# A change to a kernel

A Trainium2 kernel in raw Bass. Each change is traced through the code before it is run; then its result is given, and at the end why.

## The inputs

From the reference program:

~~~python
kernel_name = 'mk_sandwich_d1_jaxref_r8_56838a'
_drawn_inputs = setup_inputs
def setup_inputs(seed: int=0):
    np.random.seed(seed)
    _w = jnp.asarray
    def _L0_attn_setup():
        import jax, jax.numpy as jnp
        import numpy as np
        key = jax.random.key(seed)
        k1, k2, k3 = jax.random.split(key, 3)
        N, S, D = (8, 256, 128)
        x = jax.random.normal(k1, (N, S, D), dtype=jnp.float32)
        std = np.sqrt(2.0 / D).astype(np.float32)
        w_lhs = jax.random.normal(k2, (1, 1, D), dtype=jnp.float32) * std
        w_rhs = jax.random.normal(k3, (1, 1, D), dtype=jnp.float32) * std
        return {'x': x, 'w_lhs': w_lhs, 'w_rhs': w_rhs}
    _L0_attn_in = _L0_attn_setup()
    def _L0_ffn_setup():
        import jax, jax.numpy as jnp
        import numpy as np
        D_IN, D_HID = (128, 512)
        def _ternary(key, shape):
            return jax.random.randint(key, shape, -1, 2).astype(jnp.float32)
        def _tlin(x, w, s):
            return jnp.einsum('bsi,oi->bso', x, w) * s
        key = jax.random.key(seed)
        ks = jax.random.split(key, 12)
        inv = lambda fan: 1.0 / np.sqrt(fan).astype(np.float32)
        return {'x': jax.random.normal(ks[0], (4, 256, D_IN), dtype=jnp.float32), 'w1_w': _ternary(ks[1], (D_HID, D_IN)), 'w1_s': jax.random.uniform(ks[2], (D_HID,), dtype=jnp.float32) * inv(D_IN), 'w2_w': _ternary(ks[3], (D_HID, D_IN)), 'w2_s': jax.random.uniform(ks[4], (D_HID,), dtype=jnp.float32) * inv(D_IN), 'h1_w': _ternary(ks[5], (D_HID, D_HID)), 'h1_s': jax.random.uniform(ks[6], (D_HID,), dtype=jnp.float32) * inv(D_HID), 'h2_w': _ternary(ks[7], (D_HID, D_HID)), 'h2_s': jax.random.uniform(ks[8], (D_HID,), dtype=jnp.float32) * inv(D_HID), 'w3_w': _ternary(ks[9], (D_IN, D_HID)), 'w3_s': jax.random.uniform(ks[10], (D_IN,), dtype=jnp.float32) * inv(D_HID)}
    _L0_ffn_in = _L0_ffn_setup()
    _d = {'L0_attn_x': _L0_attn_in['x'], 'L0_attn_w_lhs': _L0_attn_in['w_lhs'], 'L0_attn_w_rhs': _L0_attn_in['w_rhs'], 'L0_ffn_w1_w': _L0_ffn_in['w1_w'], 'L0_ffn_w1_s': _L0_ffn_in['w1_s'], 'L0_ffn_w2_w': _L0_ffn_in['w2_w'], 'L0_ffn_w2_s': _L0_ffn_in['w2_s'], 'L0_ffn_h1_w': _L0_ffn_in['h1_w'], 'L0_ffn_h1_s': _L0_ffn_in['h1_s'], 'L0_ffn_h2_w': _L0_ffn_in['h2_w'], 'L0_ffn_h2_s': _L0_ffn_in['h2_s'], 'L0_ffn_w3_w': _L0_ffn_in['w3_w'], 'L0_ffn_w3_s': _L0_ffn_in['w3_s']}
    _x0 = _d['L0_attn_x']
    _d['L0_attn_x'] = jax.random.normal(jax.random.fold_in(jax.random.key(seed), 1), (16, 512, 128), dtype=_x0.dtype)
    del _x0
    return _d
def setup_inputs(seed=0):
    import zlib
    import numpy as np
    out = dict(_drawn_inputs(seed))
    spreads = {}
    factors = {}
    for name, (base, spread) in spreads.items():
        noise = np.random.default_rng([zlib.crc32(name.encode()), seed]).standard_normal(out[name].shape)
        drawn = base * np.exp(spread * noise) if base else spread * noise
        out[name] = jnp.asarray(drawn.astype(out[name].dtype))
    for name, factor in factors.items():
        out[name] = (out[name] * factor).astype(out[name].dtype)
    return out
~~~

## The kernel

This version passes the check below. Parts that the changes do not touch are left out, as marked.

~~~python
from contextlib import ExitStack
import concourse.bass as bass
from concourse import mybir
def sandwich_kernel(
    nc: bass.Bass,
    x_dram: bass.AP,
    weights_dram: bass.AP,
    columns_dram: bass.AP,
    out_dram: bass.AP,
):
    f32, f32r, f16, i32 = mybir.dt.float32, mybir.dt.float32r, mybir.dt.float16, mybir.dt.int32
    ALU = mybir.AluOpType
    ACT = mybir.ActivationFunctionType
    AX = mybir.AxisListType
    N, S, D = x_dram.shape
    P = 128
    T = S // P
    K = (columns_dram.shape[1] - 3) // 4
    H = K * P
    W = weights_dram.shape[1]
    EPS = 1e-5
    W1, W2, W3 = 0, H, 2 * H
    H1, H2 = 3 * H, 3 * H + K * H
    S1, S2, SH1, SH2, S3, WL, WR = 0, K, 2 * K, 3 * K, 4 * K, 4 * K + 1, 4 * K + 2
    with ExitStack() as ctx:
        def sb(name, shape, dt):
            return ctx.enter_context(nc.sbuf_tensor(name, shape, dt))
        def ps(name):
            return ctx.enter_context(nc.psum_tensor(name, [P, S], f32))
        def sem(name):
            return ctx.enter_context(nc.semaphore(name))
        ident = sb("ident", [P, P], f32)
        ones = sb("ones", [P, P], f32)
        minus_half = sb("minus_half", [P, T], f32)
        columns = sb("columns", [P, 4 * K + 3], f32)
        neg_wlr = sb("neg_wlr", [P, 1], f32)
# ... lines 37 to 51 stand in the diff
        y_out = sb("y_out", [P, T, D], f32)
        xT_hi = sb("xT_hi", [P, S], f32r)
        xT_lo = sb("xT_lo", [P, S], f32r)
        aT_hi = sb("aT_hi", [P, S], f32r)
        aT_lo = sb("aT_lo", [P, S], f32r)
        x2T_hi = sb("x2T_hi", [P, S], f32r)
        x2T_lo = sb("x2T_lo", [P, S], f32r)
        yT = sb("yT", [P, S], f32)
        neg_max = sb("neg_max", [P, T], f32)
        row_sum = sb("row_sum", [P, T], f32)
        exps = sb("exps", [P, T, S], f32)
        eT_hi = sb("eT_hi", [P, 2, T, P], f16)
# ... lines 64 to 80 stand in the diff
        lo_counted, lo_summed, lo_known = sem("lo_counted"), sem("lo_summed"), sem("lo_known")
        neg_wlr_ready = sem("neg_wlr_ready")
        xT_turned, x2T_turned, y_turned = sem("xT_turned"), sem("x2T_turned"), sem("y_turned")
        scores_done, eT_turned, pv_done = sem("scores_done"), sem("eT_turned"), sem("pv_done")
        gated_mm, h1_mm, h2_mm = sem("gated_mm"), sem("h1_mm"), sem("h2_mm")
        w3_mm = sem("w3_mm")
        xT_hi_ready = sem("xT_hi_ready")
        exp_done, eT_hi_ready = sem("exp_done"), sem("eT_hi_ready")
        gate_ready, gelu1_done, gelu2_done = sem("gate_ready"), sem("gelu1_done"), sem("gelu2_done")
        yT_ready, x2T_hi_ready = sem("yT_ready"), sem("x2T_hi_ready")
        max_ready, eT_lo_ready = sem("max_ready"), sem("eT_lo_ready")
        gated_done = sem("gated_done")
        hA_lo_ready, hB_lo_ready, hC_lo_ready = (sem(f"h{c}_lo_ready") for c in "ABC")
# ... lines 94 to 103 stand in the diff
            def __init__(self, name):
                self.stats = sb(f"{name}_stats", [P, T, 6], f32)
                self.mean_var = sb(f"{name}_mean_var", [P, T, 2], f32)
                self.var_eps = sb(f"{name}_var_eps", [P, T], f32)
                self.rstd = sb(f"{name}_rstd", [P, T], f32)
                self.scaled_mean = sb(f"{name}_scaled_mean", [P, T], f32)
                self.shift = sb(f"{name}_shift", [P, T], f32)
                self.stats_done = sem(f"{name}_stats_done")
                self.mean_var_done = sem(f"{name}_mean_var_done")
                self.chain = sem(f"{name}_chain")
        ln_x, ln_att, ln_x1, ln_y = Norm("ln_x"), Norm("ln_att"), Norm("ln_x1"), Norm("ln_y")
        rs_squared = sb("rs_squared", [P, T], f32)
        rs_eps = sb("rs_eps", [P, T], f32)
# ... lines 117 to 123 stand in the diff
                eng.sem_inc(waits_apart, 1)
# ... lines 125 to 152 stand in the diff
            def matmuls(out, pairs):
                for n, (lhs, rhs) in enumerate(pairs):
                    mm = nc.tensor.matmul(out, lhs, rhs, start=(n == 0), stop=(n == len(pairs) - 1))
                return mm
            def turn(bank, src, done):
                for t in range(T):
                    mm = nc.tensor.transpose(bank[:, t * P:(t + 1) * P], src[:, t * P:(t + 1) * P], ident[:, :])
# ... lines 160 to 184 stand in the diff
                    hi, lo = eT_hi[:, j % 2, t, :], eT_lo[:, j % 2, t, :]
                    pairs += [(hi, xn_hi[:, t, :]), (hi, xn_lo[:, t, :]), (lo, xn_hi[:, t, :])]
# ... lines 187 to 193 stand in the diff
                return pairs + ([(w_lo[:, w], hi)] if general else [])
            def gated(general, b, m):
# ... lines 196 to 291 stand in the diff
                steps(pe, make_step(False))
        @block.scalar
        def _(act):
# ... lines 295 to 302 stand in the diff
                nc.scalar.activation(exps[:, j, :], score_bank[j % 2][:, :], ACT.Exp, bias=neg_max[:, j:j + 1],
                                     scale=-1.0, accum_out=row_sum[:, j:j + 1]).then_inc(exp_done, 1)
            def split_e(b, j):
                wait(act, eT_turned, T, b, j + 1)
                wait(act, pv_done, T, b, j - 1)
                nc.scalar.copy(eT_hi[:, j % 2, :, :].rearrange("p t s -> p (t s)"), eT_bank[:, :]).then_inc(eT_hi_ready, 1)
            def silu(b, m):
                wait(act, gated_mm, K, b, m + 1)
# ... lines 311 to 365 stand in the diff
            op.then_inc(norm.stats_done, 1)
            wait(nc.vector, norm.stats_done, 1, b, 1, apart=True)
            for t in range(T):
                op = nc.vector.bn_aggr(norm.mean_var[:, t, :], norm.stats[:, t, :])
            op.then_inc(norm.mean_var_done, 1)
        @block.vector
        def _(dve):
            def minus(out, a, b):
                return nc.vector.tensor_tensor(out, a, b, ALU.subtract)
            def row_max(b, j):
                wait(dve, scores_done, T, b, j + 1)
                nc.vector.tensor_reduce(neg_max[:, j:j + 1], score_bank[j % 2][:, :], AX.X, ALU.min).then_inc(max_ready, 1)
            def split_e(b, j):
                wait(dve, eT_hi_ready, T, b, j + 1)
# ... lines 380 to 398 stand in the diff
            def split_xn(b):
                wait(dve, xn_hi_ready, 1, b, 1)
# ... lines 401 to 408 stand in the diff
                for t in range(T):
# ... lines 410 to 491 stand in the diff
                mean, var = norm.mean_var[:, :, 0], norm.mean_var[:, :, 1]
                wait(pool, norm.mean_var_done, 1, b, 1, apart=True)
                if eps is None:
                    nc.gpsimd.tensor_scalar(norm.var_eps[:, :], var, EPS, 1.0, ALU.add, ALU.mult).then_inc(norm.chain, 1)
                else:
                    nc.gpsimd.tensor_tensor(norm.var_eps[:, :], var, eps, ALU.add).then_inc(norm.chain, 1)
                wait(pool, norm.chain, 4, b, 1)
                nc.gpsimd.tensor_tensor(norm.rstd[:, :], norm.var_eps[:, :], minus_half[:, :], ALU.pow).then_inc(norm.chain, 1)
                wait(pool, norm.chain, 4, b, 2)
                nc.gpsimd.tensor_tensor(norm.scaled_mean[:, :], mean, norm.rstd[:, :], ALU.mult).then_inc(norm.chain, 1)
                wait(pool, norm.chain, 4, b, 3, apart=True)
                nc.gpsimd.tensor_scalar(norm.shift[:, :], norm.scaled_mean[:, :], -1.0, 1.0, ALU.mult, ALU.mult).then_inc(norm.chain, 1)
                wait(pool, norm.chain, 4, b, 4, apart=True)
            def shifted(norm, src, out, done):
                for t in range(T):
                    op = nc.gpsimd.tensor_scalar(out[:, t, :], src[:, t, :], 1.0, norm.shift[:, t:t + 1], ALU.mult, ALU.add)
                op.then_inc(done, 1)
            def normalized(norm, src, out, done):
                for t in range(T):
                    op = nc.gpsimd.tensor_scalar(out[:, t, :], src[:, t, :], norm.rstd[:, t:t + 1],
                                                 norm.shift[:, t:t + 1], ALU.mult, ALU.add)
                op.then_inc(done, 1)
            def prepare(b):
                rstd(ln_x, b)
# ... lines 516 to 568 stand in the diff
            pool.wait_ge(consts_zeroed, 2)
# ... lines 570 to 576 stand in the diff
    import concourse.bacc as bacc
    from concourse.bass_utils import run_bass_kernel_spmd
    def tiles(w):
        w = np.asarray(w)
        return w.T.reshape(-1, 128, w.shape[0]).transpose(1, 0, 2).reshape(128, -1)
    def column(s):
        return np.asarray(s).reshape(-1, 128).T
    arrays = {
        "x_dram": np.ascontiguousarray(L0_attn_x),
        "weights_dram": np.concatenate(
            [tiles(w) for w in (L0_ffn_w1_w, L0_ffn_w2_w, L0_ffn_w3_w, L0_ffn_h1_w, L0_ffn_h2_w)], axis=1),
# ... lines 588 to 593 left out
    shape = arrays["x_dram"].shape
    args.append(nc.dram_tensor("out_dram", shape, mybir.dt.float32, kind="ExternalOutput").ap())
    sandwich_kernel(nc, *args)
    r = run_bass_kernel_spmd(nc, [arrays], core_ids=[0])
    return r.results[0]["out_dram"]
~~~

## The check

Each version is built for the chip and then run in the instruction-level simulator with its race detector on. The run must end, and the outputs must be finite and agree with the reference within bounds. A version can fail by a data race, a semaphore race, a deadlock, NaN or inf, wrong values, a read of memory that it has not written, or a refusal by the build. The simulator fills memory that was never written with NaN and refuses most reads of bytes that still belong to an earlier tile. The race detector takes semaphore waits and drains, with what follows from them, as order. Queue order serves between TensorE's matmuls and transposes, except in the row-tile case below; on another engine it does not order a compute instruction's write after an earlier compute instruction's read, whatever the distance. It also counts as data races, when nothing orders them, two engines on one PSUM bank and 32-partition quadrant, reads included; two matmuls from different row tiles of one tiling mode into one bank and quadrant; and two Pool instructions in which different Q7 cores both read or both write the same 16 partitions, the cores being counted from each operand's start partition. A wait on an engine's compute instruction covers its earlier compute instructions. Most reads of SBUF or PSUM bytes last written under another tensor's name are refused, padding included.

## Change 1, to the kernel above

~~~diff
--- before.py
+++ after.py
@@ -37,15 +37,16 @@
         w_raw = sb("w_raw", [P, W], f32)
         w_hi = sb("w_hi", [P, W], f32r)
         w_lo = sb("w_lo", [P, W], f32r)
-        lo_mask = sb("lo_mask", [P, W], f32)
         lo_count = sb("lo_count", [P, 2], f32)
         lo_total = sb("lo_total", [P, 2], f32)
         x_in = sb("x_in", [P, T, D], f32)
+        x_res = sb("x_res", [P, T, D], f32)
         xn = sb("xn", [P, T, D], f32)
         xn_hi = sb("xn_hi", [P, T, D], f16)
         xn_lo = sb("xn_lo", [P, T, D], f16)
         x1 = sb("x1", [P, T, D], f32)
-        x1_kept = sb("x1_kept", [P, T, D], f32)
+        x1_all = sb("x1_all", [P, N, T * D], f32)
+        x1_tail = sb("x1_tail", [P, T, D], f32)
         x2n = sb("x2n", [P, T, D], f32)
         att_base = sb("att_base", [P, T, D], f32)
         ffn_base = sb("ffn_base", [P, T, D], f32)
@@ -64,17 +65,22 @@
         eT_lo = sb("eT_lo", [P, 2, T, P], f16)
         gate = sb("gate", [P, 2, S], f32)
         h_full = sb("h_full", [P, K, S], f32)
-        hA_hi, hB_hi, hC_hi = (sb(f"h{c}_hi", [P, K, S], f32r) for c in "ABC")
-        hA_lo, hB_lo, hC_lo = (sb(f"h{c}_lo", [P, K, S], f32r) for c in "ABC")
+        hA_hi, hB_hi = (sb(f"h{c}_hi", [P, K, S], f32r) for c in "AB")
+        hA_lo, hB_lo = (sb(f"h{c}_lo", [P, K, S], f32r) for c in "AB")
+        hC_hi, hC_lo = hA_hi, hA_lo
         hid_bank = [ps(f"hid_bank{m}") for m in range(4)]
         score_bank = [ps(f"score_bank{m}") for m in range(2)]
         eT_bank = ps("eT_bank")
         mix_bank = ps("mix_bank")
-        y_bank = score_bank[1]
+        w3_bank = x2T_bank = eT_bank
+        xT_bank = score_bank[0]
+        y_bank = mix_bank
         x_loaded = sem("x_loaded")
+        x_res_loaded = sem("x_res_loaded")
         w_loaded = sem("w_loaded")
         columns_loaded = sem("columns_loaded")
         out_stored = sem("out_stored")
+        x1_saved, x1_tail_loaded = sem("x1_saved"), sem("x1_tail_loaded")
         consts_zeroed = sem("consts_zeroed")
         consts_ready = sem("consts_ready")
         w_hi_ready, w_lo_ready = sem("w_hi_ready"), sem("w_lo_ready")
@@ -94,10 +100,9 @@
         xT_lo_ready = sem("xT_lo_ready")
         x2T_lo_ready, xn_lo_ready = sem("x2T_lo_ready"), sem("xn_lo_ready")
         x1_ready, y_ready = sem("x1_ready"), sem("y_ready")
-        hA_hi_ready, hB_hi_ready, hC_hi_ready = (sem(f"h{c}_hi_ready") for c in "ABC")
+        hA_hi_ready = sem("hA_hi_ready")
         xn_ready, xn_hi_ready, x2n_ready = sem("xn_ready"), sem("xn_hi_ready"), sem("x2n_ready")
         att_base_ready, ffn_base_ready = sem("att_base_ready"), sem("ffn_base_ready")
-        x1_kept_ready = sem("x1_kept_ready")
         rs_chain = sem("rs_chain")
         waits_apart = sem("waits_apart")
         class Norm:
@@ -117,7 +122,7 @@
         def wait(eng, semaphore, per, b, count, apart=False):
             if isinstance(b, int):
                 if per * b + count > 0:
-                    eng.wait_ge(semaphore, per * b + count)
+                    eng.wait_ge(semaphore, min(per * b + count, per * N))
                 return
             eng.wait_ge(semaphore, b * per + count)
             if apart:
@@ -125,28 +130,43 @@
         def x_view(dram, b):
             return dram[b, :, :].rearrange("(p t) d -> p t d", t=T)
         block = ctx.enter_context(nc.Block())
-        def steps(eng, step):
-            step(0, True, False, True)
-            step(1, True, True, True)
-            with eng.Fori(2, N - 1) as i:
-                step(i, True, True, True)
-            step(N - 1, True, True, False)
-            step(N, False, True, False)
+        class Stages:
+            def __init__(self, i, full=False):
+                def batch(b):
+                    return b if full or 0 <= b < N else None
+                self.prep, self.att, self.mid, self.ffn, self.tail = (batch(i + d) for d in (1, 0, -1, -2, -3))
+        def steps(eng, step, first=2):
+            for i in range(first, 4):
+                step(Stages(i))
+            with eng.Fori(4, N - 1) as i:
+                step(Stages(i, full=True))
+            for i in range(N - 1, N + 3):
+                step(Stages(i))
         @block.sync
         def _(sp):
             def load_x(b):
-                wait(sp, att_base_ready, 1, b, 0)
+                wait(sp, xn_ready, 1, b, 0)
                 sp.dma_start(x_in[:, :, :], x_view(x_dram, b)).then_inc(x_loaded, 16)
-            def step(i, att, ffn, prep):
-                if prep:
-                    load_x(i + 1)
-                if ffn:
-                    wait(sp, y_ready, 1, i - 1, 1)
-                    sp.dma_start(x_view(out_dram, i - 1), y_out[:, :, :]).then_inc(out_stored, 16)
+            def step(st):
+                if st.prep is not None:
+                    load_x(st.prep)
+                if st.att is not None:
+                    wait(sp, att_base_ready, 1, st.att, 0)
+                    sp.dma_start(x_res[:, :, :], x_view(x_dram, st.att)).then_inc(x_res_loaded, 16)
+                if st.mid is not None:
+                    wait(sp, x1_ready, 1, st.mid, 1)
+                    sp.dma_start(x1_all[:, st.mid, :], x1[:, :, :].rearrange("p t d -> p (t d)")).then_inc(x1_saved, 16)
+                if st.tail is not None:
+                    g = st.tail
+                    wait(sp, x1_saved, 16, g, 16)
+                    wait(sp, ffn_base_ready, 1, g, 0)
+                    sp.dma_start(x1_tail[:, :, :].rearrange("p t d -> p (t d)"), x1_all[:, g, :]).then_inc(x1_tail_loaded, 16)
+                    wait(sp, y_ready, 1, g, 1)
+                    sp.dma_start(x_view(out_dram, g), y_out[:, :, :]).then_inc(out_stored, 16)
             load_x(0)
             sp.dma_start(columns[:, :], columns_dram).then_inc(columns_loaded, 16)
             sp.dma_start(w_raw[:, :], weights_dram).then_inc(w_loaded, 16)
-            steps(sp, step)
+            steps(sp, step, first=0)
             sp.wait_ge(out_stored, 16 * N)
         @block.tensor
         def _(pe):
@@ -160,25 +180,27 @@
                 mm.then_inc(done, 1)
             def turn_x(b):
                 wait(pe, xn_ready, 1, b, 1)
-                wait(pe, x2T_lo_ready, 1, b, 0)
-                turn(mix_bank, xn[:, :, :].rearrange("p t d -> p (t d)"), xT_turned)
+                wait(pe, exp_done, T, b, -1)
+                turn(xT_bank, xn[:, :, :].rearrange("p t d -> p (t d)"), xT_turned)
             def scores(b, j):
                 if j == 0:
                     wait(pe, xT_lo_ready, 2, b, 2)
                 wait(pe, exp_done, T, b, j - 1)
-                if j == 1:
-                    wait(pe, y_ready, 1, b, -1)
                 rows = slice(j * P, (j + 1) * P)
                 matmuls(score_bank[j % 2][:, :], [
                     (aT_hi[:, rows], xT_hi[:, :]), (aT_hi[:, rows], xT_lo[:, :]), (aT_lo[:, rows], xT_hi[:, :]),
                 ]).then_inc(scores_done, 1)
             def turn_e(b, j):
                 wait(pe, exp_done, T, b, j + 1)
+                if j == 0:
+                    wait(pe, x2T_lo_ready, 1, b, 0)
                 wait(pe, eT_lo_ready, T, b, j)
                 turn(eT_bank, exps[:, j, :], eT_turned)
             def pv(b, j):
                 if j == 0:
                     wait(pe, xn_lo_ready, 1, b, 1)
+                    wait(pe, y_ready, 1, b, -2)
+                    wait(pe, x1_ready, 1, b, 0)
                 wait(pe, eT_lo_ready, T, b, j + 1)
                 pairs = []
                 for t in range(T):
@@ -187,7 +209,8 @@
                 matmuls(mix_bank[:, j * P:(j + 1) * P], pairs).then_inc(pv_done, 1)
             def turn_x2(b):
                 wait(pe, x2n_ready, 1, b, 1)
-                turn(mix_bank, x2n[:, :, :].rearrange("p t d -> p (t d)"), x2T_turned)
+                wait(pe, yT_ready, 1, b, -1)
+                turn(x2T_bank, x2n[:, :, :].rearrange("p t d -> p (t d)"), x2T_turned)
             def products(general, col, hi, lo):
                 w = slice(col, col + P)
                 pairs = [(w_hi[:, w], hi), (w_hi[:, w], lo)]
@@ -196,96 +219,115 @@
                 if m == 0:
                     wait(pe, x2T_lo_ready, 1, b, 1)
                 if m < 2:
-                    wait(pe, yT_ready, 1, b, 0)
+                    wait(pe, gelu2_done, K, b, 2 * m + 2 - K)
                 else:
                     wait(pe, gated_done, K, b, m - 1)
                 for bank, w in ((hid_bank[2 * (m % 2)], W1), (hid_bank[2 * (m % 2) + 1], W2)):
                     mm = matmuls(bank[:, :], products(general, w + m * P, x2T_hi[:, :], x2T_lo[:, :]))
                 mm.then_inc(gated_mm, 1)
-            def hidden(general, b, pair, w, hi, lo, lo_ready, bank_read, done):
-                tiles = (2 * pair, 2 * pair + 1)
-                for ks in (range(K - 1), (K - 1,)):
-                    for m in tiles:
-                        for k in ks:
-                            if pair == 0 and m == 0:
-                                wait(pe, lo_ready, K, b, k + 1)
-                            if k == 0:
-                                bank_read(m)
-                            pairs = products(general, w + k * H + m * P, hi[:, k, :], lo[:, k, :])
-                            for n, (lhs, rhs) in enumerate(pairs):
-                                mm = nc.tensor.matmul(hid_bank[m][:, :], lhs, rhs, start=(k == 0 and n == 0),
-                                                      stop=(k == K - 1 and n == len(pairs) - 1))
-                        if k == K - 1:
-                            mm.then_inc(done, 1)
-            def layer1(general, b, pair):
-                hidden(general, b, pair, H1, hA_hi, hA_lo, hA_lo_ready,
+            def hidden(general, b, tiles, ks, w, hi, lo, lo_ready, bank_read, done):
+                for m in tiles:
+                    if 0 in ks:
+                        bank_read(m)
+                    for k in ks:
+                        if m == 0:
+                            wait(pe, lo_ready, K, b, k + 1)
+                        pairs = products(general, w + k * H + m * P, hi[:, k, :], lo[:, k, :])
+                        for n, (lhs, rhs) in enumerate(pairs):
+                            mm = nc.tensor.matmul(hid_bank[m][:, :], lhs, rhs, start=(k == 0 and n == 0),
+                                                  stop=(k == K - 1 and n == len(pairs) - 1))
+                    if K - 1 in ks:
+                        mm.then_inc(done, 1)
+            def layer1(general, b, tiles, ks):
+                hidden(general, b, tiles, ks, H1, hA_hi, hA_lo, hA_lo_ready,
                        lambda m: wait(pe, gated_done, K, b, 3 + m // 2), h1_mm)
-            def layer2(general, b, pair):
-                hidden(general, b, pair, H2, hB_hi, hB_lo, hB_lo_ready,
+            def layer2(general, b, tiles, ks):
+                hidden(general, b, tiles, ks, H2, hB_hi, hB_lo, hB_lo_ready,
                        lambda m: wait(pe, gelu1_done, K, b, m + 1), h2_mm)
-            def layer3(general, b):
-                wait(pe, gelu2_done, K, b, 1)
-                for k in range(K):
+            def layer3(general, b, ks):
+                if 0 in ks:
+                    wait(pe, eT_lo_ready, T, b, 3 * T)
+                for k in ks:
                     wait(pe, hC_lo_ready, K, b, k + 1)
                     pairs = products(general, W3 + k * P, hC_hi[:, k, :], hC_lo[:, k, :])
                     for n, (lhs, rhs) in enumerate(pairs):
-                        mm = nc.tensor.matmul(hid_bank[0][:, :], lhs, rhs, start=(k == 0 and n == 0),
+                        mm = nc.tensor.matmul(w3_bank[:, :], lhs, rhs, start=(k == 0 and n == 0),
                                               stop=(k == K - 1 and n == len(pairs) - 1))
-                mm.then_inc(w3_mm, 1)
+                if K - 1 in ks:
+                    mm.then_inc(w3_mm, 1)
             def turn_y(b):
                 wait(pe, yT_ready, 1, b, 1)
+                wait(pe, x1_ready, 1, b, 3)
                 turn(y_bank, yT, y_turned)
             def make_step(general):
-                def step(i, att, ffn, prep):
-                    f = i - 1
-                    if ffn:
+                def step(st):
+                    a, f, g = st.att, st.ffn, st.tail
+                    if f is not None:
                         gated(general, f, 0)
-                    if att:
-                        scores(i, 0)
-                        scores(i, 1)
-                    if ffn:
+                    if g is not None:
+                        layer3(general, g, (0, 1))
+                    if f is not None:
                         gated(general, f, 1)
-                    if att:
-                        scores(i, 2)
-                        scores(i, 3)
-                        turn_e(i, 0)
-                    if ffn:
+                    if g is not None:
+                        layer3(general, g, (2, 3))
+                    if a is not None:
+                        scores(a, 0)
+                        scores(a, 1)
+                    if f is not None:
                         gated(general, f, 2)
-                    if att:
-                        turn_e(i, 1)
-                    if ffn:
                         gated(general, f, 3)
-                    if att:
-                        pv(i, 0)
-                        turn_e(i, 2)
-                        pv(i, 1)
-                    if ffn:
-                        layer1(general, f, 0)
-                    if att:
-                        turn_e(i, 3)
-                        pv(i, 2)
-                    if ffn:
-                        layer1(general, f, 1)
-                    if att:
-                        pv(i, 3)
-                    if ffn:
-                        layer2(general, f, 0)
-                        layer2(general, f, 1)
-                    if att:
-                        turn_x2(i)
-                    if ffn:
-                        layer3(general, f)
-                    if prep:
-                        turn_x(i + 1)
-                    if ffn:
-                        turn_y(f)
+                    if g is not None:
+                        turn_y(g)
+                    if f is not None:
+                        layer1(general, f, (0, 1), (0, 1))
+                        layer1(general, f, (0, 1), (2,))
+                    if st.mid is not None:
+                        turn_x2(st.mid)
+                    if a is not None:
+                        scores(a, 2)
+                        scores(a, 3)
+                    if f is not None:
+                        layer1(general, f, (0, 1), (3,))
+                    if a is not None:
+                        turn_e(a, 0)
+                    if f is not None:
+                        layer1(general, f, (2,), range(K))
+                    if a is not None:
+                        turn_e(a, 1)
+                    if f is not None:
+                        layer1(general, f, (3,), range(K))
+                    if a is not None:
+                        pv(a, 0)
+                    if f is not None:
+                        layer2(general, f, (0, 1), (0, 1))
+                    if a is not None:
+                        turn_e(a, 2)
+                        pv(a, 1)
+                    if f is not None:
+                        layer2(general, f, (0, 1), (2,))
+                        layer2(general, f, (0, 1), (3,))
+                    if a is not None:
+                        turn_e(a, 3)
+                        pv(a, 2)
+                    if st.prep is not None:
+                        turn_x(st.prep)
+                    if f is not None:
+                        layer2(general, f, (2,), range(K))
+                    if a is not None:
+                        pv(a, 3)
+                    if f is not None:
+                        layer2(general, f, (3,), range(K))
                 return step
             pe.wait_ge(consts_ready, 2)
             turn_x(0)
+            common = make_step(False)
+            common(Stages(0))
             pe.wait_ge(lo_counted, 2)
-            nc.tensor.matmul(score_bank[0][:, 0:2], ones[:, :], lo_count[:, :], start=True, stop=True).then_inc(lo_summed, 1)
+            pe.wait_ge(eT_lo_ready, T)
+            nc.tensor.matmul(eT_bank[:, 0:2], ones[:, :], lo_count[:, :], start=True, stop=True).then_inc(lo_summed, 1)
             pe.wait_ge(lo_known, 1)
             any_lo = pe.value_load(lo_total[0:1, 0:1].bitcast(i32))
+            common(Stages(1))
             with pe.If(any_lo != 0):
                 steps(pe, make_step(True))
             with pe.Else():
@@ -295,8 +337,8 @@
             def split_x(b):
                 wait(act, xT_turned, 1, b, 1)
                 wait(act, scores_done, T, b, 0)
-                nc.scalar.copy(xT_hi[:, :], mix_bank[:, :]).then_inc(xT_hi_ready, 1)
-                nc.scalar.mul(aT_hi[:, :], mix_bank[:, :], neg_wlr[:, 0:1]).then_inc(xT_hi_ready, 1)
+                nc.scalar.copy(xT_hi[:, :], xT_bank[:, :]).then_inc(xT_hi_ready, 1)
+                nc.scalar.mul(aT_hi[:, :], xT_bank[:, :], neg_wlr[:, 0:1]).then_inc(xT_hi_ready, 1)
             def softmax(b, j):
                 wait(act, max_ready, T, b, j + 1)
                 wait(act, eT_turned, T, b, j + 1 - T)
@@ -311,55 +353,68 @@
                 wait(act, gated_done, K, b, m - 1)
                 nc.scalar.activation(gate[:, m % 2, :], hid_bank[2 * (m % 2)][:, :], ACT.Silu,
                                      scale=columns[:, S1 + m:S1 + m + 1]).then_inc(gate_ready, 1)
-            def gelu(b, m, mm, col, last_lo, done):
+            def gelu(b, m, mm, col, last_lo, hi, hi_used, per, count, done):
                 wait(act, mm, K, b, m + 1)
                 wait(act, last_lo, K, b, m + 1)
-                nc.scalar.activation(h_full[:, m, :], hid_bank[m][:, :], ACT.Gelu,
-                                     scale=columns[:, col + m:col + m + 1]).then_inc(done, 1)
-            def step(i, att, ffn, prep):
-                f = i - 1
-                if att:
-                    for j in range(T):
-                        softmax(i, j)
-                if ffn:
+                if m == 0:
+                    wait(act, hi_used, per, b, count)
+                scale = columns[:, col + m:col + m + 1]
+                nc.scalar.activation(h_full[:, m, :], hid_bank[m][:, :], ACT.Gelu, scale=scale)
+                nc.scalar.activation(hi[:, m, :], hid_bank[m][:, :], ACT.Gelu, scale=scale).then_inc(done, 1)
+            def gelu1(b, m):
+                gelu(b, m, h1_mm, SH1, hA_lo_ready, hB_hi, h2_mm, K, 0, gelu1_done)
+            def gelu2(b, m):
+                gelu(b, m, h2_mm, SH2, hB_lo_ready, hC_hi, h1_mm, K, K, gelu2_done)
+            def step(st):
+                a, f, g = st.att, st.ffn, st.tail
+                if f is not None:
                     silu(f, 0)
-                if att:
-                    split_e(i, 0)
-                if ffn:
                     silu(f, 1)
-                if att:
-                    split_e(i, 1)
-                if ffn:
+                if g is not None:
+                    wait(act, w3_mm, 1, g, 1)
+                    wait(act, y_turned, 1, g, 0)
+                    nc.scalar.mul(yT[:, :], w3_bank[:, :], columns[:, S3:S3 + 1]).then_inc(yT_ready, 1)
+                if f is not None:
                     silu(f, 2)
                     silu(f, 3)
-                if att:
-                    split_e(i, 2)
-                if ffn:
-                    gelu(f, 0, h1_mm, SH1, hA_lo_ready, gelu1_done)
-                    gelu(f, 1, h1_mm, SH1, hA_lo_ready, gelu1_done)
-                if att:
-                    split_e(i, 3)
-                if ffn:
-                    gelu(f, 2, h1_mm, SH1, hA_lo_ready, gelu1_done)
-                    gelu(f, 3, h1_mm, SH1, hA_lo_ready, gelu1_done)
-                    for m in range(K):
-                        gelu(f, m, h2_mm, SH2, hB_lo_ready, gelu2_done)
-                if att:
-                    wait(act, x2T_turned, 1, i, 1)
-                    wait(act, gated_mm, K, i, 0)
-                    nc.scalar.copy(x2T_hi[:, :], mix_bank[:, :]).then_inc(x2T_hi_ready, 1)
-                if ffn:
-                    wait(act, w3_mm, 1, f, 1)
-                    wait(act, y_turned, 1, f, 0)
-                    nc.scalar.mul(yT[:, :], hid_bank[0][:, :], columns[:, S3:S3 + 1]).then_inc(yT_ready, 1)
-                if prep:
-                    split_x(i + 1)
+                if a is not None:
+                    softmax(a, 0)
+                    softmax(a, 1)
+                if st.mid is not None:
+                    wait(act, x2T_turned, 1, st.mid, 1)
+                    wait(act, gated_mm, K, st.mid, 0)
+                    nc.scalar.copy(x2T_hi[:, :], x2T_bank[:, :]).then_inc(x2T_hi_ready, 1)
+                if a is not None:
+                    softmax(a, 2)
+                    softmax(a, 3)
+                    split_e(a, 0)
+                if f is not None:
+                    gelu1(f, 0)
+                    gelu1(f, 1)
+                if a is not None:
+                    split_e(a, 1)
+                if f is not None:
+                    gelu1(f, 2)
+                    gelu1(f, 3)
+                if a is not None:
+                    split_e(a, 2)
+                if f is not None:
+                    gelu2(f, 0)
+                    gelu2(f, 1)
+                if a is not None:
+                    split_e(a, 3)
+                if st.prep is not None:
+                    split_x(st.prep)
+                if f is not None:
+                    gelu2(f, 2)
+                    gelu2(f, 3)
             act.wait_ge(columns_loaded, 16)
             act.wait_ge(neg_wlr_ready, 1)
             split_x(0)
+            step(Stages(0))
             act.wait_ge(w_loaded, 16)
             nc.scalar.copy(w_hi[:, :], w_raw[:, :]).then_inc(w_hi_ready, 1)
-            steps(act, step)
+            steps(act, step, first=1)
         def statistics(norm, b, tile):
             for t in range(T):
                 op = nc.vector.bn_stats(norm.stats[:, t, :], tile(t))
@@ -380,19 +435,25 @@
                 minus(eT_lo[:, j % 2, :, :].rearrange("p t s -> p (t s)"), eT_bank[:, :],
                       eT_hi[:, j % 2, :, :].rearrange("p t s -> p (t s)")).then_inc(eT_lo_ready, 1)
             def gated(b, m):
+                wait(dve, hC_lo_ready, K, b, m + 1 - K)
                 wait(dve, gate_ready, K, b, m + 1)
                 nc.vector.scalar_tensor_tensor(h_full[:, m, :], hid_bank[2 * (m % 2) + 1][:, :],
                                                columns[:, S2 + m:S2 + m + 1], gate[:, m % 2, :],
                                                ALU.mult, ALU.mult).then_inc(gated_done, 1)
+            def high_A(b, m):
+                if m == 0:
+                    wait(dve, w3_mm, 1, b, 0)
+                wait(dve, gated_done, K, b, m + 1)
+                nc.vector.tensor_copy(hA_hi[:, m, :], h_full[:, m, :]).then_inc(hA_hi_ready, 1)
             def split_h(b, m, hi_ready, hi, lo, lo_ready):
                 wait(dve, hi_ready, K, b, m + 1)
                 minus(lo[:, m, :], h_full[:, m, :], hi[:, m, :].bitcast(f32)).then_inc(lo_ready, 1)
             def split_A(b, m):
                 split_h(b, m, hA_hi_ready, hA_hi, hA_lo, hA_lo_ready)
             def split_B(b, m):
-                split_h(b, m, hB_hi_ready, hB_hi, hB_lo, hB_lo_ready)
+                split_h(b, m, gelu1_done, hB_hi, hB_lo, hB_lo_ready)
             def split_C(b, m):
-                split_h(b, m, hC_hi_ready, hC_hi, hC_lo, hC_lo_ready)
+                split_h(b, m, gelu2_done, hC_hi, hC_lo, hC_lo_ready)
             def x_statistics(b):
                 dve.wait_ge(x_loaded, b * 16 + 16)
                 statistics(ln_x, b, lambda t: x_in[:, t, :])
@@ -401,8 +462,8 @@
                 minus(xn_lo[:, :, :], xn[:, :, :], xn_hi[:, :, :]).then_inc(xn_lo_ready, 1)
             def split_x(b):
                 wait(dve, xT_hi_ready, 2, b, 2)
-                minus(xT_lo[:, :], mix_bank[:, :], xT_hi[:, :].bitcast(f32)).then_inc(xT_lo_ready, 1)
-                nc.vector.scalar_tensor_tensor(aT_lo[:, :], mix_bank[:, :], neg_wlr[:, 0:1], aT_hi[:, :].bitcast(f32),
+                minus(xT_lo[:, :], xT_bank[:, :], xT_hi[:, :].bitcast(f32)).then_inc(xT_lo_ready, 1)
+                nc.vector.scalar_tensor_tensor(aT_lo[:, :], xT_bank[:, :], neg_wlr[:, 0:1], aT_hi[:, :].bitcast(f32),
                                                ALU.mult, ALU.subtract).then_inc(xT_lo_ready, 1)
             def scaled_add(norm, b, src, base, base_ready, out, done):
                 wait(dve, base_ready, 1, b, 1)
@@ -410,82 +471,89 @@
                     op = nc.vector.scalar_tensor_tensor(out[:, t, :], src[:, t * P:(t + 1) * P], norm.rstd[:, t:t + 1],
                                                         base[:, t, :], ALU.mult, ALU.add)
                 op.then_inc(done, 1)
-            def step(i, att, ffn, prep):
-                f = i - 1
-                if att:
-                    for j in range(T):
-                        row_max(i, j)
-                if ffn:
+            def step(st):
+                a, b, f, g = st.att, st.mid, st.ffn, st.tail
+                if b is not None:
+                    wait(dve, x1_saved, 16, b, 0)
+                    wait(dve, x2n_ready, 1, b, 0)
+                    scaled_add(ln_att, b, mix_bank, att_base, att_base_ready, x1, x1_ready)
+                    wait(dve, x1_ready, 1, b, 1)
+                    statistics(ln_x1, b, lambda t: x1[:, t, :])
+                if f is not None:
                     gated(f, 0)
-                if att:
-                    split_e(i, 0)
-                if ffn:
                     gated(f, 1)
+                    high_A(f, 0)
+                if a is not None:
+                    row_max(a, 0)
+                if f is not None:
                     split_A(f, 0)
-                if att:
-                    split_e(i, 1)
-                if ffn:
+                    high_A(f, 1)
+                if a is not None:
+                    row_max(a, 1)
+                if f is not None:
+                    split_A(f, 1)
                     gated(f, 2)
-                    split_A(f, 1)
                     gated(f, 3)
+                    high_A(f, 2)
+                    high_A(f, 3)
                     split_A(f, 2)
                     split_A(f, 3)
-                if att:
-                    split_e(i, 2)
-                if prep:
-                    pass
-                if ffn:
+                if g is not None:
+                    wait(dve, y_turned, 1, g, 1)
+                    statistics(ln_y, g, lambda t: y_bank[:, t * P:(t + 1) * P])
+                if b is not None:
+                    wait(dve, x2T_hi_ready, 1, b, 1)
+                    minus(x2T_lo[:, :], x2T_bank[:, :], x2T_hi[:, :].bitcast(f32)).then_inc(x2T_lo_ready, 1)
+                if a is not None:
+                    row_max(a, 2)
+                    row_max(a, 3)
+                    split_xn(a)
+                if g is not None:
+                    wait(dve, out_stored, 16, g, 0)
+                    scaled_add(ln_y, g, y_bank, ffn_base, ffn_base_ready, y_out, y_ready)
+                if a is not None:
+                    split_e(a, 0)
+                if st.prep is not None:
+                    x_statistics(st.prep)
+                if f is not None:
                     split_B(f, 0)
                     split_B(f, 1)
-                if att:
-                    split_e(i, 3)
-                    wait(dve, pv_done, T, i, T)
-                    statistics(ln_att, i, lambda t: mix_bank[:, t * P:(t + 1) * P])
-                if ffn:
+                if a is not None:
+                    split_e(a, 1)
+                if f is not None:
                     split_B(f, 2)
                     split_B(f, 3)
-                if att:
-                    wait(dve, x1_kept_ready, 1, i, 0)
-                    scaled_add(ln_att, i, mix_bank, att_base, att_base_ready, x1, x1_ready)
-                    wait(dve, x1_ready, 1, i, 1)
-                    statistics(ln_x1, i, lambda t: x1[:, t, :])
-                if ffn:
+                if a is not None:
+                    split_e(a, 2)
+                if f is not None:
                     split_C(f, 0)
-                if prep:
-                    x_statistics(i + 1)
-                if ffn:
                     split_C(f, 1)
+                if a is not None:
+                    split_e(a, 3)
+                if st.prep is not None:
+                    split_x(st.prep)
+                if a is not None:
+                    wait(dve, pv_done, T, a, T)
+                    statistics(ln_att, a, lambda t: mix_bank[:, t * P:(t + 1) * P])
+                if f is not None:
                     split_C(f, 2)
-                if prep:
-                    split_xn(i + 1)
-                if ffn:
                     split_C(f, 3)
-                if att:
-                    wait(dve, x2T_hi_ready, 1, i, 1)
-                    minus(x2T_lo[:, :], mix_bank[:, :], x2T_hi[:, :].bitcast(f32)).then_inc(x2T_lo_ready, 1)
-                if prep:
-                    split_x(i + 1)
-                if ffn:
-                    wait(dve, y_turned, 1, f, 1)
-                    statistics(ln_y, f, lambda t: y_bank[:, t * P:(t + 1) * P])
-                    wait(dve, out_stored, 16, f, 0)
-                    scaled_add(ln_y, f, y_bank, ffn_base, ffn_base_ready, y_out, y_ready)
             dve.wait_ge(columns_loaded, 16)
             nc.vector.scalar_tensor_tensor(neg_wlr[:, :], columns[:, WL:WL + 1], -1.0, columns[:, WR:WR + 1],
                                            ALU.mult, ALU.mult).then_inc(neg_wlr_ready, 1)
             dve.wait_ge(neg_wlr_ready, 1)
             x_statistics(0)
-            split_xn(0)
             split_x(0)
+            step(Stages(0))
             dve.wait_ge(w_hi_ready, 1)
             minus(w_lo[:, :], w_raw[:, :], w_hi[:, :].bitcast(f32)).then_inc(w_lo_ready, 1)
             nc.vector.memset(lo_count[:, 1:2], 0.0).then_inc(lo_counted, 1)
             dve.wait_ge(w_lo_ready, 1)
-            nc.vector.tensor_scalar(lo_mask[:, :], w_lo[:, :].bitcast(f32), 0.0, None, ALU.not_equal, ALU.add,
+            nc.vector.tensor_scalar(w_raw[:, :], w_lo[:, :].bitcast(f32), 0.0, None, ALU.not_equal, ALU.add,
                                     accum_out=lo_count[:, 0:1]).then_inc(lo_counted, 1)
             dve.wait_ge(lo_summed, 1)
-            nc.vector.tensor_copy(lo_total[:, :], score_bank[0][:, 0:2]).then_inc(lo_known, 1)
-            steps(dve, step)
+            nc.vector.tensor_copy(lo_total[:, :], eT_bank[:, 0:2]).then_inc(lo_known, 1)
+            steps(dve, step, first=1)
         @block.gpsimd
         def _(pool):
             def rstd(norm, b, eps=None):
@@ -516,53 +584,35 @@
                 wait(pool, xT_turned, 1, b, 0)
                 wait(pool, xn_lo_ready, 1, b, 0, apart=True)
                 normalized(ln_x, x_in, xn, xn_ready)
+            def high_xn(b):
                 wait(pool, xn_ready, 1, b, 1)
                 wait(pool, pv_done, T, b, 0, apart=True)
                 nc.gpsimd.tensor_copy(xn_hi[:, :, :], xn[:, :, :]).then_inc(xn_hi_ready, 1)
-            def high(b, m, ready, used, used_per, hi, done):
-                if m == 0:
-                    wait(pool, used, used_per, b, 0)
-                wait(pool, ready, K, b, m + 1, apart=True)
-                nc.gpsimd.tensor_copy(hi[:, m, :], h_full[:, m, :]).then_inc(done, 1)
-            def step(i, att, ffn, prep):
-                f = i - 1
-                if ffn:
-                    for m in range(K):
-                        high(f, m, gated_done, h1_mm, K, hA_hi, hA_hi_ready)
-                    for m in range(2):
-                        high(f, m, gelu1_done, h2_mm, K, hB_hi, hB_hi_ready)
-                if att:
-                    wait(pool, exp_done, T, i, T)
+            def step(st):
+                a, b, g = st.att, st.mid, st.tail
+                if b is not None:
+                    rstd(ln_x1, b)
+                    wait(pool, x2T_turned, 1, b, 0, apart=True)
+                    normalized(ln_x1, x1, x2n, x2n_ready)
+                if a is not None:
+                    high_xn(a)
+                if g is not None:
+                    rstd(ln_y, g)
+                    wait(pool, x1_tail_loaded, 16, g, 16)
+                    wait(pool, y_ready, 1, g, 0, apart=True)
+                    shifted(ln_y, x1_tail, ffn_base, ffn_base_ready)
+                if st.prep is not None:
+                    prepare(st.prep)
+                if a is not None:
+                    wait(pool, exp_done, T, a, T)
                     nc.gpsimd.tensor_tensor(rs_squared[:, :], row_sum[:, :], row_sum[:, :], ALU.mult).then_inc(rs_chain, 1)
-                    wait(pool, rs_chain, 2, i, 1, apart=True)
+                    wait(pool, rs_chain, 2, a, 1, apart=True)
                     nc.gpsimd.tensor_scalar(rs_eps[:, :], rs_squared[:, :], EPS, 1.0, ALU.mult, ALU.mult).then_inc(rs_chain, 1)
-                    wait(pool, rs_chain, 2, i, 2)
-                    rstd(ln_att, i, rs_eps[:, :])
-                    wait(pool, x1_ready, 1, i, 0, apart=True)
-                    shifted(ln_att, x_in, att_base, att_base_ready)
-                if ffn:
-                    for m in range(2, K):
-                        high(f, m, gelu1_done, h2_mm, K, hB_hi, hB_hi_ready)
-                if att:
-                    rstd(ln_x1, i)
-                    wait(pool, x1_ready, 1, i, 1)
-                    wait(pool, x2T_turned, 1, i, 0, apart=True)
-                    normalized(ln_x1, x1, x2n, x2n_ready)
-                if ffn:
-                    high(f, 0, gelu2_done, w3_mm, 1, hC_hi, hC_hi_ready)
-                if prep:
-                    prepare(i + 1)
-                if ffn:
-                    for m in range(1, K):
-                        high(f, m, gelu2_done, w3_mm, 1, hC_hi, hC_hi_ready)
-                    rstd(ln_y, f)
-                    wait(pool, x1_kept_ready, 1, f, 1)
-                    wait(pool, y_ready, 1, f, 0, apart=True)
-                    shifted(ln_y, x1_kept, ffn_base, ffn_base_ready)
-                if att:
-                    if ffn:
-                        wait(pool, ffn_base_ready, 1, f, 1, apart=True)
-                    nc.gpsimd.tensor_copy(x1_kept[:, :, :], x1[:, :, :]).then_inc(x1_kept_ready, 1)
+                    wait(pool, rs_chain, 2, a, 2)
+                    rstd(ln_att, a, rs_eps[:, :])
+                    wait(pool, x_res_loaded, 16, a, 16)
+                    wait(pool, x1_ready, 1, a, 0, apart=True)
+                    shifted(ln_att, x_res, att_base, att_base_ready)
             nc.gpsimd.memset(ident[:, :], 0.0).then_inc(consts_zeroed, 1)
             nc.gpsimd.memset(minus_half[:, :], -0.5).then_inc(consts_zeroed, 1)
             nc.gpsimd.memset(ones[:, :], 1.0).then_inc(consts_ready, 1)
@@ -570,7 +620,7 @@
             nc.gpsimd.affine_select(out=ident[:, :], in_=ident[:, :], compare_op=ALU.not_equal, fill=1.0, base=0,
                                     pattern=[[-1, P]], channel_multiplier=1).then_inc(consts_ready, 1)
             prepare(0)
-            steps(pool, step)
+            steps(pool, step, first=0)
 def kernel(L0_attn_x, L0_attn_w_lhs, L0_attn_w_rhs, L0_ffn_w1_w, L0_ffn_w1_s, L0_ffn_w2_w, L0_ffn_w2_s,
            L0_ffn_h1_w, L0_ffn_h1_s, L0_ffn_h2_w, L0_ffn_h2_s, L0_ffn_w3_w, L0_ffn_w3_s):
     import numpy as np
~~~

### Trace

1. The diff, in order.
   - SBUF: drops `lo_mask`, `x1_kept`, `hC_*`; adds `x_res`, `x1_all`, `x1_tail`; `hC_hi, hC_lo = hA_hi, hA_lo`.
   - PSUM: `w3_bank = x2T_bank = eT_bank`, `xT_bank = score_bank[0]`, `y_bank = mix_bank`.
   - Semaphores: `x_res_loaded`, `x1_saved`, `x1_tail_loaded` in; `hB_hi_ready`, `hC_hi_ready`, `x1_kept_ready` out.
   - `wait` clamps integer targets at `per * N`. `Stages` runs prep i+1, att i, mid i-1, ffn i-2, tail i-3.
   - Sync, PE, ACT, DVE and Pool streams are reordered. `w_raw` takes the mask; the high copies move to DVE and ACT.

2. Sizes: N=16, T=4, K=4, W=5632. Bytes per partition: removed 22528 + 2048 + 16384; added 32768 + 2048 + 2048. The net is 4096 less, so space holds.

3. Trips. Hand-run steps are 0 to 3, `Fori(4, 15)` runs 4 to 14, then 15 to 18. At i=4 the batches are 5,4,3,2,1; at i=14 they are 15,14,13,12,11; at i=18 only tail 15 is left. PE does Stages(0) and (1) before the `If`, then `first=2`; ACT and DVE do Stages(0), then `first=1`; SP and Pool use `first=0`. Each engine runs each stage once.

4. SP and the shared DMA semaphore. Could `wait(sp, x1_saved, 16, g, 16)` be met by later saves? DVE waits `x1_saved` 16·b before writing x1 of batch b, and SP issues save b only after `x1_ready` b+1. Saves 0..b-1 have thus fully landed before save b starts, so one is in flight at a time. `x_res` reloads after `att_base_ready`, `x1_tail` after `ffn_base_ready`, `x_in` after `xn_ready`; each of those consumers waited for its load. `x1_all[:, g, :]` keeps partitions in dim 0 and a contiguous row, and is written under its own name before its read.

5. `eT_bank`, now with four uses.
   - layer3(g) waits `eT_lo_ready` 4g+12, all batches through i-1.
   - turn_x2(i-1) waits `yT_ready` i-2, which is g+1, so ACT has read the w3 result.
   - turn_e(a,0) waits `x2T_lo_ready` a, so ACT and DVE have finished x2T.
   - Steps 1 and 2 have no layer3: does turn_x2(1) run over split_e(1,3)? PE already ran pv(1,3), which waits `eT_lo_ready` 8; that orders it.
   - The count matmul waits `eT_lo_ready` 4 and PE then waits `lo_known`, after DVE's read.
   - Step 17: gated(15,0) waits `x2T_lo_ready` 16 before layer3(14). Step 18: turn_y(14) had waited for yT(14).

6. `mix_bank`. turn_y(g) waits `x1_ready` g+3, that is batch i-1's residual read. pv(a,0) waits `y_ready` a-2 (tail a-3) and `x1_ready` a. In steps 16 to 18 there is no pv: can turn_y(14) overwrite y(13) while DVE reads it? In step 16 DVE issues `scaled_add(ln_y...)` before split_B(14), and PE's layer2(14) waits `hB_lo_ready`. That wait covers the earlier DVE reads. Step 17 does the same for turn_y(15).

7. `xT_bank`. turn_x(b) waits `exp_done` 4b-1, exp 2 of batch b-1, the last reader of score_bank[0]; row_max 2 precedes that exp through `max_ready`. scores(b,0) waits `xT_lo_ready` 2b+2, after ACT's and DVE's reads.

8. hid banks. Layer 3 left bank 0, so dropping the yT wait needs a replacement: gated(b,0) waits gelu2_done 4b-2 (banks 0,1), gated(b,1) waits 4b (banks 2,3). Both Gelu reads come at or before that increment. layer1 waits gated_done 3 or 4; layer2 waits gelu1_done m+1. Each bank has one accumulation group, started at k=0 only; interleaved groups lie in different banks.

9. `hA` shared with `hC`. high_A(f,0) waits `w3_mm` f, so layer3(f-1) is done; layer3 itself waited all `hC_lo_ready`, covering DVE's old reads of hC_hi. gelu2(f,0) waits `h1_mm` 4f+4, hence every layer1 read and split_A. split_C follows gelu2_done. For `hB_hi`, gelu1 waits `h2_mm` 4f. For `h_full`, gated waits `hC_lo_ready` 4f+m-3, and each gelu waits the previous lo split.

10. Removed Pool waits. `row_sum`: may softmax(a+1,0) overwrite it while Pool squares it? DVE starts step a+1 with `att_base_ready` a+1, after Pool's rs chain, and its row_max releases the exp. `xn` waits `xT_turned` and `xn_lo_ready`; xn_lo implies high_xn finished. LayerNorm statistics tiles are held by x2n_ready, ffn_base_ready, att_base_ready, or x_loaded behind xn_ready. `x1` waits x1_saved and x2n_ready. `ffn_base` waits y_ready.

11. `w_raw` as mask: DVE waited `w_hi_ready` (ACT's read) and `w_lo_ready` (its own read). Only the accumulator is used afterwards.

12. Deadlock, middle step. gated 2 on PE needs DVE gated 0, which sits before high_A(f,0). That waits on layer3, earlier in PE order. row_max 0 and 1 need scores issued before gated 2. ACT: yT needs layer3 and precedes silu 2; gated 2 on DVE needs silu 2. turn_x2 needs x2n, whose Pool work needs only DVE's opening block. scores 2 needs softmax 0. split_e 1 needs turn_e 1, after gelu1 0 and 1 whose h1_mm precedes turn_e 0. turn_e 3 needs split_e 2, before gelu2 0; split_e 3 needs gelu2 0 and 1, whose layer2 tiles precede turn_e 3. turn_x needs x_statistics(prep) after split_e 0, with the load issued at the step's start. The tail also needs x1_tail, whose load stands in SP's order behind the `x1_ready` wait that DVE's opening block meets. No cycle appears.

13. Start and end. Stages(0) needs neither weights nor `lo_known`. Clamped targets (`x1_ready` 16, `eT_lo_ready` 64) equal the full totals, so they are reachable. The largest DMA target is 256.

14. Operands: DVE copies f32 to f32r in SBUF; ACT writes Gelu into f32r SBUF; Pool touches SBUF only. The Trainium skill does not say how many registers dynamic waits consume, and nothing printed shows a shortage.

15. The riskiest new access is turn_y into `mix_bank` in steps 17 and 18, closed by layer2's `wait(pe, lo_ready, K, b, k + 1)` on hB_lo. Every traced hazard closes, and the forecast is a pass, with residual doubt about build limits on dynamic SBUF slices and registers.

Verdict before the run: it passes the check (chance of passing: 82 in 100).

### Result

The version passed the check.

## Why change 1 passed

A near version deadlocked:

~~~text
DeadlockException: Deadlock detected!
simulate(): machine quiescent with 10 timeline(s) still parked — deadlock:
  The program has branches, so an instruction said to be still to come may never run.
  Core 0: PE is stuck at I-2940 (EventSemaphore, just before kernel.py:254): eT_lo_ready (Sem134) is 64 and must be >= 68. Everything found on this core that adds to it has run; DVE I-4213 (TensorTensor, kernel.py:429) is the last in program order.
[cut]
~~~

From that version to this one:

~~~diff
--- before.py
+++ after.py
@@ -123,5 +123,5 @@
             if isinstance(b, int):
                 if per * b + count > 0:
-                    eng.wait_ge(semaphore, per * b + count)
+                    eng.wait_ge(semaphore, min(per * b + count, per * N))
                 return
             eng.wait_ge(semaphore, b * per + count)
~~~

The likeliest break is the drain: the tail runs three batches behind, so its waits count attention work of later batches that do not exist at the end.

`wait(pe, eT_lo_ready, T, b, 3 * T)` in layer 3 asks for 4g + 12. For g = 13 that is 64, exactly the 4 · 16 increments that split_e makes. For g = 14, in step 17, it is 68, and for g = 15 it is 72.

`eng.wait_ge(semaphore, min(per * b + count, per * N))` lowers both to 64. The near version differs only in that line, and its message reports PE parked with eT_lo_ready at 64 and 68 required, which fits layer3(14). A wait above all the increments that can ever run never ends; that follows from the code's counts and is confirmed by the message.

The clamp drops no order: 64 already means that every split_e read of `eT_bank` is done. `wait(pe, x1_ready, 1, b, 3)` in turn_y would likewise ask for 17 and 18 against 16 increments (not run). The loop branch is not clamped and needs no clamp: tail reaches 11 there, so the layer 3 target is at most 4 · 11 + 12 = 56, below 64.

The trace in hindsight. Step 13 decided it: it set the clamped targets, `x1_ready` 16 and `eT_lo_ready` 64, equal to the totals, and both recount. It did not write out the unclamped 68 and 72, or 17 and 18, that make the clamp necessary. Steps 5 and 6 give the order that those waits carry, and step 12 the middle-step progress; their counts hold. The pass settles the doubt of steps 14 and 15 about registers and build limits for this build in the simulator. Behaviour on the chip is not run.

To carry over. When a software pipeline gains stages and a late stage waits on counts from batches ahead of it, compute each such target for the last batches against the total number of increments, and check that any clamp still covers every real access.
